# A change to a kernel

A Trainium2 kernel in raw Bass. Each change is traced through the code before it is run; then its result is given, and at the end why.

## The inputs

From the reference program:

~~~python
kernel_name = 'mk_lm_tower_d1_tok_ids1024_r4_ae53a8'
~~~

The reference program's inputs, by name, type and shape:

~~~text
x: int32 [16, 128]
mask_BS_i1_0: int32 [16, 128]
L0_tok_emb: float32 [28, 256]
L0_tok_pca_lookup: float32 [28, 20]
L0_tok_proj_w: float32 [20, 256]
L0_tok_proj_b: float32 [256]
L0_tok_fus_w: float32 [512, 256]
L0_tok_fus_b: float32 [256]
L0_tok_ln_g: float32 [256]
L0_tok_ln_b: float32 [256]
L0_attn_Wq: float32 [256, 256]
L0_attn_Wv: float32 [256, 256]
L0_attn_q_norm_w: float32 [16, 16]
L0_attn_v_norm_w: float32 [16, 16]
L0_ffn_w1: float32 [1024, 256]
L0_ffn_conv_w: float32 [1024, 1, 3]
L0_ffn_conv_b: float32 [1024]
L0_ffn_w2: float32 [256, 1024]
~~~

## The kernel

This version passes the check below. Parts that the changes do not touch are left out, as marked.

~~~python
import concourse.bass as bass
from concourse import mybir
from contextlib import ExitStack
F32 = mybir.dt.float32
F16 = mybir.dt.float16
I32 = mybir.dt.int32
I8 = mybir.dt.int8
ALU = mybir.AluOpType
ACT = mybir.ActivationFunctionType
AX = mybir.AxisListType
B, T, D = 16, 128, 256
V, PCA = 28, 20
NH, DH = 16, 16
HID = 1024
U = 2
NP = B // U
KC = D // 128
NJ = HID // 128
C = T // 2
NG = 4
EPS = 1e-5
RMS_EPS = 1e-8
XS = 256.0
QMAX = 127.0
ROUND = 1.5 * 2.0 ** 23
def lm_tower_kernel(nc, ids, mask, embT, pcaT, projwT, projb, fusw, fusb, ln_g, ln_b,
                    wqT, wvT, qw, vw, w1T, convw, convb, w2T, out):
    ctx = ExitStack()
    with ctx:
        def sb(name, shape, dt=F32):
            return ctx.enter_context(nc.sbuf_tensor(name, shape, dt))
        def pb(name):
            return ctx.enter_context(nc.psum_tensor(name, [128, 512], F32))
        def sem(name):
            return ctx.enter_context(nc.semaphore(name))
# ... lines 36 to 68 left out
        cw_x = sb("cw_x", [128, NJ, 3])
        cb_s = sb("cb_s", [128, NJ])
# ... lines 71 to 76 left out
        parity = sb("parity", [128, 2])
# ... lines 78 to 83 left out
        sq_junk = sb("sq_junk", [128, D])
        ssf = sb("ssf", [128, U])
# ... lines 86 to 88 left out
        mv1 = sb("mv1", [128, U, 2])
        var1 = sb("var1", [128, U])
        rstd1 = sb("rstd1", [128, U])
        X = sb("X", [128, U, D])
        XT = sb("XT", [128, KC, U, T])
        KM = sb("KM", [128, KC * U * 2, 2, C])
        QT = sb("QT", [128, KC, U, T])
        QP = sb("QP", [128, KC * U, NG, T])
        Qsq = sb("Qsq", [128, KC, U, T])
        Vsq = sb("Vsq", [128, U * D])
        ss = sb("ss", [128, 64])
        ssv = sb("ssv", [128, 64])
        sneg = sb("sneg", [128, 64])
        rsq = sb("rsq", [128, 64])
        rr = sb("rr", [128, 64])
        Vn = sb("Vn", [128, U, D])
        VD = sb("VD", [128, U, 2, D])
        BD = sb("BD", [128, U * KC, 128])
        ST = [sb(f"ST{k}", [128, 512]) for k in range(KC)]
# ... lines 108 to 119 left out
        adeq = sb("adeq", [128, U])
        xq8 = sb("xq8", [128, U, D], I8)
        xs = sb("xs", [128, 2, U, D], F16)
        xsT = sb("xsT", [128, 2 * U * KC * 128], F16)
        xsT_v = xsT[:, :].rearrange("p (h u k t) -> p h u k t", h=2, u=U, k=KC)
        hid = sb("hid", [128, NJ, U, T])
        mx = sb("mx", [128, 2, U * T])
        mx1 = sb("mx1", [128, U * T])
        hmax = sb("hmax", [128, U])
        hmc = sb("hmc", [128, U])
# ... lines 130 to 132 left out
        rb = sb("rb", [128, U * T])
        hq = sb("hq", [128, NJ, U, T], F16)
        y = sb("y", [128, U, D])
        PA = [pb("PA0"), pb("PA1")]
        PS = [pb("PS0"), pb("PS1")]
        PO = pb("PO")
        HB = [pb("PH0"), pb("PH1")]
        PY = pb("PY")
        def hidps(j):
            return HB[j % 2][:, 0:U * T]
        def stream(g, u):
            return h[:, bass.ds(g * (U * D) + u * D, D)]
        hid_f = hid[:, :, :, :].rearrange("p j u t -> p (j u t)")
        hq_f = hq[:, :, :, :].rearrange("p j u t -> p (j u t)")
        ld_ids, ld_tab, ld_tab2, ld_att, ld_w1, ld_w2, ld_small = (sem(n) for n in (
            "ld_ids", "ld_tab", "ld_tab2", "ld_att", "ld_w1", "ld_w2", "ld_small"))
        pool_c = sem("pool_c")
# ... lines 150 to 157 left out
        fused_ps, ssf_ok, rstd0_v, rstd0_ok = sem("fused_ps"), sem("ssf_ok"), sem("rstd0_v"), sem("rstd0_ok")
        h1_ok, bn1_ok, mv1_ok, rstd1_v, rstd1_ok = (sem(n) for n in (
            "h1_ok", "bn1_ok", "mv1_ok", "rstd1_v", "rstd1_ok"))
        bn1_seen, bn2_seen, sp_seen = sem("bn1_seen"), sem("bn2_seen"), sem("sp_seen")
        x_ok, xt_ps, xt_ok, km_ok = sem("x_ok"), sem("xt_ps"), sem("xt_ok"), sem("km_ok")
        qt_ps, v_ps, qt_ok, qsq_ok, vsq_ok = sem("qt_ps"), sem("v_ps"), sem("qt_ok"), sem("qsq_ok"), sem("vsq_ok")
        ssq_ps, ss_ok = sem("ssq_ps"), sem("ss_ok")
        rr_c = sem("rr_c")
        qp_ok, vn_ok, vd_ok = sem("qp_ok"), sem("vn_ok"), sem("vd_ok")
        state_ps, bd_ok, s_ps, st_ok, av_ps = sem("state_ps"), sem("bd_ok"), sem("s_ps"), sem("st_ok"), sem("av_ps")
        o1_ok, o2_ok, h2_ok = sem("o1_ok"), sem("o2_ok"), sem("h2_ok")
# ... lines 169 to 171 left out
        xq_ok, xs_hi, xs_ok, xst_ps, xst_ok = (sem(n) for n in ("xq_ok", "xs_hi", "xs_ok", "xst_ps", "xst_ok"))
        h_ps, tap1_ok, tap0_ok, conv_ok, silu_ok = (sem(n) for n in (
            "h_ps", "tap1_ok", "tap0_ok", "conv_ok", "silu_ok"))
        mx_c, mx_ok, mt_ps = sem("mx_c"), sem("mx_ok"), sem("mt_ps")
        b_c = sem("b_c")
        rb_ps, rb_ok, hs_ok, hq_ok, y_ps, y_ok, out_done = (sem(n) for n in (
            "rb_ps", "rb_ok", "hs_ok", "hq_ok", "y_ps", "y_ok", "out_done"))
        def wait(eng, s, value):
            if not (isinstance(value, int) and value <= 0):
                eng.wait_ge(s, value)
        def pipeline(eng, step):
            def pair(n):
                return n if 0 <= n < NP else None
            for n in range(3):
                step(pair(n), pair(n - 1), pair(n - 2), pair(n - 3))
            with eng.Fori(3, NP) as n:
                step(n, n - 1, n - 2, n - 3)
            for n in range(NP, NP + 3):
                step(pair(n), pair(n - 1), pair(n - 2), pair(n - 3))
        def on(stage, g, *part):
            if g is not None:
                stage(g, *part)
        block = ctx.enter_context(nc.Block())
# ... lines 195 to 217 left out
            def features(g):
                wait(sp, fused_ps, 2 * g)
                sp.sem_inc(sp_seen, 1)
                if isinstance(g, int) and g == 0:
                    wait(sp, feat_ok, 128)
                sp.dma_start(feat_p[:, :], feat[:, bass.ds(g * (U * T), U * T)]).then_inc(featp_ok, 16)
# ... lines 224 to 243 left out
            def store(g):
                wait(sp, y_ok, g + 1)
                sp.dma_start(out[bass.ds(g * U, U), :, :].rearrange("b t d -> t b d"),
                             y[:, :, :]).then_inc(out_done, 16)
            def step(a, b, c, d):
                on(features, a)
                on(spread_q, a)
                on(store, d)
                on(spread_v, a)
# ... lines 253 to 255 left out
        def _(pool):
# ... lines 257 to 275 left out
            def inv_root0(g):
                wait(pool, ssf_ok, 2 * g + 2)
                wait(pool, h1_ok, 2 * g)
                nc.gpsimd.tensor_tensor(var0[:, :], ssf[:, :], epsf[:, :], ALU.add).then_inc(rstd0_v, 1)
                wait(pool, rstd0_v, g + 1)
                nc.gpsimd.tensor_tensor(rstd0[:, :], var0[:, :], neghalf[:, 0:U], ALU.pow).then_inc(rstd0_ok, 1)
            def inv_root1(g):
                wait(pool, mv1_ok, 2 * g + 2)
                wait(pool, x_ok, g)
                nc.gpsimd.tensor_tensor(var1[:, :], mv1[:, :, 1], epsf[:, :], ALU.add).then_inc(rstd1_v, 1)
                wait(pool, rstd1_v, g + 1)
                nc.gpsimd.tensor_tensor(rstd1[:, :], var1[:, :], neghalf[:, 0:U], ALU.pow).then_inc(rstd1_ok, 1)
# ... lines 288 to 297 left out
            def inv_root2(g):
# ... lines 299 to 301 left out
                wait(pool, rstd2_v, g + 1)
                nc.gpsimd.tensor_tensor(rstd2[:, :], var2[:, :], neghalf[:, 0:U], ALU.pow).then_inc(rstd2_ok, 1)
            def quantise(g, c):
                if c == 0:
                    wait(pool, rb_ok, g + 1)
                part = hid[:, 2 * c:2 * c + 2, :, :].rearrange("p j u t -> p j (u t)")
                nc.gpsimd.tensor_tensor(part, part, rb[:, None, :].to_broadcast([128, 2, U * T]), ALU.mult
                                        ).then_inc(hs_ok, 1)
            def step(a, b, c, d):
                on(quantise, d, 0)
                on(quantise, d, 1)
                on(inv_root0, a)
                on(quantise, d, 2)
                on(inv_root1, a)
                on(quantise, d, 3)
                on(residual, b)
                on(inv_root2, b)
            pipeline(pool, step)
        @block.scalar
        def _(act):
            for dst, src in ((embT_s[:, :, :], embT.rearrange("(k p) v -> p k v", p=128)),
# ... lines 323 to 330 left out
            act.wait_ge(pf_ps, 1)
            nc.scalar.activation(pf_s[:, :], PA[0][0:PCA, 0:D], ACT.Copy).then_inc(pf_ok, 1)
            act.wait_ge(pool_c, 8)
            nc.scalar.activation(ident16[:, :], ident[:, :], ACT.Copy).then_inc(pf_ok, 1)
            def squares0(g):
                for u in range(U):
                    wait(act, fused_ps, 2 * g + u + 1)
                    wait(act, rstd0_v, g)
                    wait(act, ssf_ok, 2 * g + u)
                    nc.scalar.activation(sq_junk[:, :], PA[u][:, 0:D], ACT.Square, scale=D ** -0.5,
                                         accum_out=ssf[:, u:u + 1]).then_inc(ssf_ok, 1)
            def take_xt(g):
                wait(act, xt_ps, g + 1)
                wait(act, v_ps, g)
                wait(act, km_ok, g)
                nc.scalar.activation(XT[:, :, :, :].rearrange("p k u t -> p (k u t)"), PA[0][:, :],
                                     ACT.Copy).then_inc(xt_ok, 1)
            def take_q(g):
                if isinstance(g, int) and g == 0:
                    wait(act, ld_att, 64)
                wait(act, qt_ps, g + 1)
                wait(act, qp_ok, 64 * g)
                wait(act, av_ps, 4 * g)
                for k in range(KC):
                    ins = nc.scalar.activation(QT[:, k, :, :].rearrange("p u t -> p (u t)"),
                                               PA[1][:, k * U * T:(k + 1) * U * T], ACT.Copy,
                                               scale=qw_s[:, k:k + 1])
                ins.then_inc(qt_ok, 1)
                wait(act, ssq_ps, g)
                nc.scalar.activation(Qsq[:, :, :, :].rearrange("p k u t -> p (k u t)"), PA[1][:, :],
                                     ACT.Square, scale=DH ** -0.5).then_inc(qsq_ok, 1)
            def square_v(g):
                wait(act, v_ps, g + 1)
                wait(act, ss_ok, 2 * g)
                nc.scalar.activation(Vsq[:, :], PA[0][:, :], ACT.Square, scale=DH ** -0.5).then_inc(vsq_ok, 1)
            def take_xs(g):
                wait(act, xst_ps, g + 1)
                wait(act, h_ps, 8 * g)
                nc.scalar.activation(xsT[:, :], PS[0][:, :].bitcast(F16), ACT.Copy).then_inc(xst_ok, 1)
            def tap1(g, j):
                if isinstance(g, int) and g == 0 and j == 0:
                    wait(act, w_ok, 3)
                wait(act, hq_ok, 4 * g + j // 2 - 3)
                wait(act, h_ps, 8 * g + j + 1)
                nc.scalar.activation(hid[:, j, :, :].rearrange("p u t -> p (u t)"), hidps(j), ACT.Identity,
                                     bias=cb_s[:, j:j + 1], scale=cw_x[:, j, 1:2]).then_inc(tap1_ok, 1)
            def silu(g, c):
                wait(act, conv_ok, 8 * g + 2 * c + 2)
                part = hid_f[:, c * 512:(c + 1) * 512]
                nc.scalar.activation(part, part, ACT.Silu).then_inc(silu_ok, 1)
            def take_rb(g):
                wait(act, rb_ps, g + 1)
                nc.scalar.activation(rb[:, :], PY[:, 256:512], ACT.Copy).then_inc(rb_ok, 1)
            w_junk = hid_f[:, :]
            def weight_sums():
                act.wait_ge(ld_w1, 16)
                nc.scalar.activation(w_junk, w1_s[:, :], ACT.Abs, accum_out=wabs[:, 0:1]).then_inc(wabs_ok, 1)
                act.wait_ge(ld_w2, 16)
                act.wait_ge(wabs_ok, 1)
                nc.scalar.activation(w_junk, w2_s[:, :], ACT.Abs, accum_out=wabs[:, 1:2]).then_inc(wabs_ok, 1)
            def step(a, b, c, d):
                on(take_rb, d)
                on(tap1, c, 0)
                on(squares0, a)
                on(tap1, c, 1)
                on(tap1, c, 2)
                on(tap1, c, 3)
                on(silu, c, 0)
                on(take_xt, a)
                on(tap1, c, 4)
                on(tap1, c, 5)
                on(silu, c, 1)
                on(take_q, a)
                on(square_v, a)
                if isinstance(a, int) and a == 0:
                    weight_sums()
                on(tap1, c, 6)
                on(tap1, c, 7)
                on(silu, c, 2)
                on(silu, c, 3)
                on(take_xs, b)
            pipeline(act, step)
        @block.tensor
        def _(pe):
# ... lines 415 to 437 left out
            def transpose_x(g):
                wait(pe, x_ok, g + 1)
                for k in range(KC):
                    for u in range(U):
                        at = (k * U + u) * T
                        ins = nc.tensor.transpose(PA[0][:, at:at + T], X[:, u, k * 128:(k + 1) * 128], ident[:, :])
                ins.then_inc(xt_ps, 1)
            def project(g):
                if isinstance(g, int) and g == 0:
                    wait(pe, ld_att, 64)
                wait(pe, xt_ok, g + 1)
                wait(pe, h1_ok, 2 * g + 2)
                for m in range(KC):
                    for k in range(KC):
                        ins = nc.tensor.matmul(PA[1][:, m * U * T:(m + 1) * U * T],
                                               wq_s[:, k, m * 128:(m + 1) * 128],
                                               XT[:, k, :, :].rearrange("p u t -> p (u t)"),
                                               start=(k == 0), stop=(k == KC - 1))
                ins.then_inc(qt_ps, 1)
                for u in range(U):
                    for k in range(KC):
                        ins = nc.tensor.matmul(PA[0][:, u * D:(u + 1) * D], XT[:, k, u, :], wv_s[:, k, :],
                                               start=(k == 0), stop=(k == KC - 1))
                ins.then_inc(v_ps, 1)
# ... lines 462 to 546 left out
            def down(g):
                if isinstance(g, int) and g == 0:
                    wait(pe, w_ok, 2)
                wait(pe, hq_ok, 4 * g + 4)
                for u in range(U):
                    for j in range(NJ):
                        ins = nc.tensor.matmul(PY[:, u * D:(u + 1) * D], hq[:, j, u, :], w2q[:, j, :],
                                               start=(j == 0), stop=(j == NJ - 1))
                ins.then_inc(y_ps, 1)
            def weight_sums():
                pe.wait_ge(wabs_ok, 2)
                nc.tensor.matmul(PY[:, 0:2], ones[:, :], wabs[:, :], start=True, stop=True).then_inc(wsum_ps, 1)
            def step(a, b, c, d):
                on(scores, b, 0, 0)
                on(scores, b, 0, 1)
                on(state, b)
                on(spread_scale, d)
                on(fuse, a)
                on(attend, b, 0, 0)
                on(scores, b, 1, 0)
                on(hidden, c, 0)
                on(hidden, c, 1)
                on(attend, b, 0, 1)
                on(scores, b, 1, 1)
                on(hidden, c, 2)
                on(attend, b, 1, 0)
                on(attend, b, 1, 1)
                on(hidden, c, 3)
                on(transpose_x, a)
                on(hidden, c, 4)
                on(down, d)
                on(project, a)
                on(hidden, c, 5)
                on(hidden, c, 6)
                on(sum_q, a)
                on(hidden, c, 7)
                if isinstance(a, int) and a == 0:
                    weight_sums()
                on(turn_max, c)
                on(transpose_xs, b)
            pipeline(pe, step)
        @block.vector
        def _(dve):
# ... lines 590 to 600 left out
            def seqs(t):
                return t[:, :].rearrange("p (b t) -> p b t", b=4)
# ... lines 603 to 638 left out
            dve.wait_ge(dve_c, 18)
            dve.wait_ge(ld_tab2, 32)
            nc.vector.tensor_tensor(table[:, D:2 * D], table[:, 0:D], lng_b[:, :], ALU.mult).then_inc(tab_ok, 1)
            def ternary_weights():
                dve.wait_ge(wsum_ps, 1)
                nc.vector.tensor_scalar(wmean[:, :], PY[:, 0:2], 1.0 / (D * HID), 1e-5, ALU.mult, ALU.max
                                        ).then_inc(dve_c, 1)
                dve.wait_ge(dve_c, 19)
                nc.vector.reciprocal(winv[:, :], wmean[:, :]).then_inc(dve_c, 1)
                dve.wait_ge(dve_c, 20)
                dve.wait_ge(ld_small, 32)
                w1q_f = w1q[:, :, :].rearrange("p k n -> p (k n)")
                w2q_f = w2q[:, :, :].rearrange("p j n -> p (j n)")
                nc.vector.tensor_scalar(w8[:, :], w1_s[:, :], winv[:, 0:1], None, ALU.mult).then_inc(dve_c, 1)
                dve.wait_ge(dve_c, 21)
                nc.vector.tensor_scalar(w1q_f, w8[:, :], 1.0, -1.0, ALU.min, ALU.max).then_inc(w_ok, 1)
                dve.wait_ge(w_ok, 1)
                nc.vector.tensor_scalar(w8[:, :], w2_s[:, :], winv[:, 1:2], None, ALU.mult).then_inc(dve_c, 1)
                dve.wait_ge(dve_c, 22)
                nc.vector.tensor_scalar(w2q_f, w8[:, :], 1.0, -1.0, ALU.min, ALU.max).then_inc(w_ok, 1)
                nc.vector.tensor_scalar(cw_x[:, :, :].rearrange("p j n -> p (j n)"),
                                        cw_s[:, :, :].rearrange("p j n -> p (j n)"),
                                        wmean[:, 0:1], 1.0 / XS, ALU.mult, ALU.mult).then_inc(w_ok, 1)
            def embed(g):
                wait(dve, rstd0_ok, g + 1)
                for u in range(U):
                    nc.vector.scalar_tensor_tensor(out=stream(g, u), in0=PA[u][:, D:2 * D], scalar=rstd0[:, u:u + 1],
                                                   in1=lnb_b[:, :], op0=ALU.mult, op1=ALU.add).then_inc(h1_ok, 1)
                wait(dve, h1_ok, 2 * g + 2)
                dve.sem_inc(bn1_seen, 1)
                for u in range(U):
                    nc.vector.bn_stats(bst[:, u, :], stream(g, u)).then_inc(bn1_ok, 1)
                wait(dve, rstd1_v, g)
                for u in range(U):
                    wait(dve, bn1_ok, 2 * g + u + 1)
                    dve.sem_inc(bn1_seen, 1)
                    nc.vector.bn_aggr(mv1[:, u, :], bst[:, u, :]).then_inc(mv1_ok, 1)
            def normalise(g):
                wait(dve, rstd1_ok, g + 1)
                wait(dve, state_ps, g)
                for u in range(U):
                    ins = nc.vector.tensor_scalar(X[:, u, :], stream(g, u), mv1[:, u, 0:1], rstd1[:, u:u + 1],
                                                  ALU.subtract, ALU.mult)
                ins.then_inc(x_ok, 1)
            def split_parity(g):
                wait(dve, xt_ok, g + 1)
                wait(dve, s_ps, 4 * g)
                for r in range(2):
                    ins = nc.vector.tensor_scalar(KM[:, :, r, :],
                                                  XT[:, :, :, :].rearrange("p k u (b m) -> p (k u b) m", b=2),
                                                  parity[:, r:r + 1], None, ALU.mult)
                ins.then_inc(km_ok, 1)
            def sums(g):
                wait(dve, vsq_ok, g + 1)
                nc.vector.tensor_reduce(ss[:, 32:64], Vsq[:, :].rearrange("p (n e) -> p n e", e=DH),
                                        AX.X, ALU.add).then_inc(ss_ok, 1)
                wait(dve, ssq_ps, g + 1)
                nc.vector.tensor_copy(ss[:, 0:32], PA[1][:, 0:32]).then_inc(ss_ok, 1)
            def inv_roots_qv(g):
                wait(dve, ss_ok, 2 * g + 2)
                wait(dve, o1_ok, g)
                nc.vector.tensor_scalar(ssv[:, :], ss[:, :], RMS_EPS, None, ALU.add).then_inc(rr_c, 1)
                wait(dve, rr_c, 12 * g + 1)
                nc.vector.tensor_scalar(sneg[:, :], ssv[:, :], -0.5, None, ALU.mult).then_inc(rr_c, 1)
                nc.vector.tensor_scalar(rr[:, :].bitcast(I32), ssv[:, :].bitcast(I32), -0.5, float(0x5F3759DF),
                                        ALU.mult, ALU.add).then_inc(rr_c, 1)
                for n in range(3):
                    wait(dve, rr_c, 12 * g + 3 + 3 * n)
                    nc.vector.tensor_tensor(rsq[:, :], rr[:, :], rr[:, :], ALU.mult).then_inc(rr_c, 1)
                    wait(dve, rr_c, 12 * g + 4 + 3 * n)
                    nc.vector.tensor_tensor(rsq[:, :], rsq[:, :], sneg[:, :], ALU.mult).then_inc(rr_c, 1)
                    wait(dve, rr_c, 12 * g + 5 + 3 * n)
                    nc.vector.scalar_tensor_tensor(out=rr[:, :], in0=rsq[:, :], scalar=1.5, in1=rr[:, :],
                                                   op0=ALU.add, op1=ALU.mult).then_inc(rr_c, 1)
            def scale_v(g):
                wait(dve, rr_c, 12 * g + 12)
                wait(dve, vd_ok, 64 * g)
                nc.vector.tensor_tensor(Vn[:, :, :].rearrange("p u (n e) -> p (u n) e", e=DH),
                                        PA[0][:, :].rearrange("p (n e) -> p n e", e=DH),
                                        rr[:, 32:64, None].to_broadcast([128, 32, DH]), ALU.mult).then_inc(vn_ok, 1)
# ... lines 719 to 742 left out
                    wait(dve, bn2_ok, 2 * g + u + 1)
                    dve.sem_inc(bn2_seen, 1)
                    nc.vector.bn_aggr(mv2[:, u, :], bst2[:, u, :]).then_inc(mv2_ok, 1)
            def quantise_x(g):
                wait(dve, rstd2_ok, g + 1)
                for u in range(U):
                    nc.vector.tensor_scalar(xn[:, u, :], stream(g, u), mv2[:, u, 0:1],
                                            rstd2[:, u:u + 1], ALU.subtract, ALU.mult).then_inc(xn_ok, 1)
                wait(dve, xn_ok, 2 * g + 2)
                nc.vector.tensor_reduce(amax[:, :], xn[:, :, :], AX.X, ALU.max, apply_absolute_value=True
                                        ).then_inc(a_c, 1)
                wait(dve, a_c, 5 * g + 1)
                nc.vector.tensor_scalar(amc[:, :], amax[:, :], 1e-5, None, ALU.max).then_inc(a_c, 1)
                wait(dve, a_c, 5 * g + 2)
                nc.vector.reciprocal(ainv[:, :], amc[:, :]).then_inc(a_c, 1)
                nc.vector.tensor_scalar(adeq[:, :], amc[:, :], 1.0 / QMAX, XS, ALU.mult, ALU.mult).then_inc(a_c, 1)
                wait(dve, a_c, 5 * g + 4)
                nc.vector.tensor_scalar(ascale[:, :], ainv[:, :], QMAX, None, ALU.mult).then_inc(a_c, 1)
                wait(dve, a_c, 5 * g + 5)
                for u in range(U):
                    nc.vector.tensor_scalar(xq8[:, u, :], xn[:, u, :], ascale[:, u:u + 1], None, ALU.mult
                                            ).then_inc(xq_ok, 1)
                wait(dve, xst_ps, g)
                for u in range(U):
                    wait(dve, xq_ok, 2 * g + u + 1)
                    nc.vector.tensor_scalar(xs[:, 0, u, :], xq8[:, u, :], adeq[:, u:u + 1], None, ALU.mult
                                            ).then_inc(xs_hi, 1)
                for u in range(U):
                    wait(dve, xs_hi, 2 * g + u + 1)
                    nc.vector.scalar_tensor_tensor(out=xs[:, 1, u, :], in0=xq8[:, u, :], scalar=adeq[:, u:u + 1],
                                                   in1=xs[:, 0, u, :], op0=ALU.mult, op1=ALU.subtract
                                                   ).then_inc(xs_ok, 1)
            def conv(g, j):
                wait(dve, tap1_ok, 8 * g + j + 1)
                ps = hidps(j).rearrange("p (u t) -> p u t", u=U)
                nc.vector.scalar_tensor_tensor(out=hid[:, j, :, 1:T], in0=ps[:, :, 0:T - 1], scalar=cw_x[:, j, 0:1],
                                               in1=hid[:, j, :, 1:T], op0=ALU.mult, op1=ALU.add).then_inc(tap0_ok, 1)
                wait(dve, tap0_ok, 8 * g + j + 1)
                nc.vector.scalar_tensor_tensor(out=hid[:, j, :, 0:T - 1], in0=ps[:, :, 1:T], scalar=cw_x[:, j, 2:3],
                                               in1=hid[:, j, :, 0:T - 1], op0=ALU.mult, op1=ALU.add
                                               ).then_inc(conv_ok, 1)
            def hid_max(g, c):
                wait(dve, silu_ok, 4 * g + 2 * c + 2)
                if c == 0:
                    wait(dve, mx_ok, g)
                nc.vector.tensor_reduce(mx[:, c, :],
                                        hid[:, 4 * c:4 * c + 4, :, :].rearrange("p j u t -> p (u t) j"),
                                        AX.X, ALU.max, apply_absolute_value=True).then_inc(mx_c, 1)
                if c == 1:
                    wait(dve, mx_c, 2 * g + 2)
                    wait(dve, mt_ps, g)
                    nc.vector.tensor_tensor(mx1[:, :], mx[:, 0, :], mx[:, 1, :], ALU.max).then_inc(mx_ok, 1)
            def hid_scales(g):
# ... lines 796 to 802 left out
                wait(dve, b_c, 5 * g + 3)
                nc.vector.tensor_scalar(hscale[:, :], hinv[:, :], QMAX, None, ALU.mult).then_inc(b_c, 1)
                nc.vector.tensor_scalar(hdeq[:, :], hmc[:, :], wmean[:, 1:2], 1.0 / QMAX, ALU.mult, ALU.mult
                                        ).then_inc(b_c, 1)
            def round_hid(g, c):
                wait(dve, hs_ok, 4 * g + c + 1)
                if c == 0:
                    wait(dve, y_ps, g)
                nc.vector.tensor_scalar(hq_f[:, c * 512:(c + 1) * 512], hid_f[:, c * 512:(c + 1) * 512],
                                        ROUND, ROUND, ALU.add, ALU.subtract).then_inc(hq_ok, 1)
            def finish(g):
                wait(dve, y_ps, g + 1)
                wait(dve, b_c, 5 * g + 5)
                wait(dve, out_done, 16 * g)
                for u in range(U):
                    ins = nc.vector.scalar_tensor_tensor(
                        out=y[:, u, :], in0=PY[:, u * D:(u + 1) * D], scalar=hdeq[:, u:u + 1],
                        in1=stream(g, u), op0=ALU.mult, op1=ALU.add)
                ins.then_inc(y_ok, 1)
            def step(a, b, c, d):
                on(mask_scores, b, 0, 0)
                on(mask_scores, b, 0, 1)
                on(mask_state, b)
                on(round_hid, d, 0)
                on(mask_scores, b, 1, 0)
                on(round_hid, d, 1)
                on(conv, c, 0)
                on(mask_scores, b, 1, 1)
                on(embed, a)
                on(round_hid, d, 2)
                on(conv, c, 1)
                on(conv, c, 2)
                on(scale_out, b)
                on(round_hid, d, 3)
                on(conv, c, 3)
                on(normalise, a)
                on(conv, c, 4)
                on(moments2, b)
                on(split_parity, a)
                on(conv, c, 5)
                on(hid_max, c, 0)
                on(finish, d)
                on(quantise_x, b)
                on(conv, c, 6)
                on(sums, a)
                on(inv_roots_qv, a)
                on(scale_v, a)
                on(conv, c, 7)
                if isinstance(a, int) and a == 0:
                    ternary_weights()
                on(hid_max, c, 1)
                on(hid_scales, c)
            pipeline(dve, step)
_INS = ["ids", "mask", "embT", "pcaT", "projwT", "projb", "fusw", "fusb", "ln_g", "ln_b",
        "wqT", "wvT", "qw", "vw", "w1T", "convw", "convb", "w2T"]
def kernel(x, mask_BS_i1_0, L0_tok_emb, L0_tok_pca_lookup, L0_tok_proj_w, L0_tok_proj_b, L0_tok_fus_w,
# ... lines 859 to 880 left out
    for name in _INS:
        arr = np.ascontiguousarray(data[name])
        arrays[f"in_{name}_dram"] = arr
        args.append(nc.dram_tensor(f"in_{name}_dram", arr.shape, mybir.dt.from_np(arr.dtype),
                                   kind="ExternalInput").ap())
    args.append(nc.dram_tensor("out_0_dram", (B, T, D), F32, kind="ExternalOutput").ap())
# ... lines 887 to 890 left out
~~~

## The check

Each version is built for the chip and then run in the instruction-level simulator with its race detector on. The run must end, and the outputs must be finite and agree with the reference within bounds. A version can fail by a data race, a semaphore race, a deadlock, NaN or inf, wrong values, a read of memory that it has not written, or a refusal by the build. The simulator fills memory that was never written with NaN and refuses most reads of bytes that still belong to an earlier tile.

## Change 1, to the kernel above

~~~diff
--- before.py
+++ after.py
@@ -89,6 +89,7 @@
         mv1 = sb("mv1", [128, U, 2])
         var1 = sb("var1", [128, U])
         rstd1 = sb("rstd1", [128, U])
+        shift1 = sb("shift1", [128, U])
         X = sb("X", [128, U, D])
         XT = sb("XT", [128, KC, U, T])
         KM = sb("KM", [128, KC * U * 2, 2, C])
@@ -123,6 +124,8 @@
         xsT = sb("xsT", [128, 2 * U * KC * 128], F16)
         xsT_v = xsT[:, :].rearrange("p (h u k t) -> p h u k t", h=2, u=U, k=KC)
         hid = sb("hid", [128, NJ, U, T])
+        tap = sb("tap", [128, 2, 2, U, T])
+        hs = sb("hs", [128, NJ, U, T])
         mx = sb("mx", [128, 2, U * T])
         mx1 = sb("mx1", [128, U * T])
         hmax = sb("hmax", [128, U])
@@ -143,6 +146,7 @@
         def stream(g, u):
             return h[:, bass.ds(g * (U * D) + u * D, D)]
         hid_f = hid[:, :, :, :].rearrange("p j u t -> p (j u t)")
+        hs_f = hs[:, :, :, :].rearrange("p j u t -> p (j u t)")
         hq_f = hq[:, :, :, :].rearrange("p j u t -> p (j u t)")
         ld_ids, ld_tab, ld_tab2, ld_att, ld_w1, ld_w2, ld_small = (sem(n) for n in (
             "ld_ids", "ld_tab", "ld_tab2", "ld_att", "ld_w1", "ld_w2", "ld_small"))
@@ -158,6 +162,7 @@
         fused_ps, ssf_ok, rstd0_v, rstd0_ok = sem("fused_ps"), sem("ssf_ok"), sem("rstd0_v"), sem("rstd0_ok")
         h1_ok, bn1_ok, mv1_ok, rstd1_v, rstd1_ok = (sem(n) for n in (
             "h1_ok", "bn1_ok", "mv1_ok", "rstd1_v", "rstd1_ok"))
+        shift1_ok, rnd_ok = sem("shift1_ok"), sem("rnd_ok")
         bn1_seen, bn2_seen, sp_seen = sem("bn1_seen"), sem("bn2_seen"), sem("sp_seen")
         x_ok, xt_ps, xt_ok, km_ok = sem("x_ok"), sem("xt_ps"), sem("xt_ok"), sem("km_ok")
         qt_ps, v_ps, qt_ok, qsq_ok, vsq_ok = sem("qt_ps"), sem("v_ps"), sem("qt_ok"), sem("qsq_ok"), sem("vsq_ok")
@@ -304,18 +309,28 @@
             def quantise(g, c):
                 if c == 0:
                     wait(pool, rb_ok, g + 1)
-                part = hid[:, 2 * c:2 * c + 2, :, :].rearrange("p j u t -> p j (u t)")
-                nc.gpsimd.tensor_tensor(part, part, rb[:, None, :].to_broadcast([128, 2, U * T]), ALU.mult
+                wait(pool, hq_ok, 4 * g + c - 3)
+                nc.gpsimd.tensor_tensor(hs[:, 2 * c:2 * c + 2, :, :].rearrange("p j u t -> p j (u t)"),
+                                        hid[:, 2 * c:2 * c + 2, :, :].rearrange("p j u t -> p j (u t)"),
+                                        rb[:, None, :].to_broadcast([128, 2, U * T]), ALU.mult
                                         ).then_inc(hs_ok, 1)
+            def add_tap(g, c):
+                wait(pool, conv_ok, 8 * g + 2 * c + 2)
+                part = hid[:, 2 * c:2 * c + 2, :, 1:T]
+                nc.gpsimd.tensor_tensor(part, part, tap[:, c % 2, :, :, 0:T - 1], ALU.add).then_inc(tap0_ok, 1)
             def step(a, b, c, d):
                 on(quantise, d, 0)
+                on(add_tap, c, 0)
                 on(quantise, d, 1)
                 on(inv_root0, a)
                 on(quantise, d, 2)
+                on(add_tap, c, 1)
                 on(inv_root1, a)
                 on(quantise, d, 3)
                 on(residual, b)
+                on(add_tap, c, 2)
                 on(inv_root2, b)
+                on(add_tap, c, 3)
             pipeline(pool, step)
         @block.scalar
         def _(act):
@@ -332,17 +347,29 @@
             nc.scalar.activation(pf_s[:, :], PA[0][0:PCA, 0:D], ACT.Copy).then_inc(pf_ok, 1)
             act.wait_ge(pool_c, 8)
             nc.scalar.activation(ident16[:, :], ident[:, :], ACT.Copy).then_inc(pf_ok, 1)
-            def squares0(g):
-                for u in range(U):
-                    wait(act, fused_ps, 2 * g + u + 1)
-                    wait(act, rstd0_v, g)
-                    wait(act, ssf_ok, 2 * g + u)
-                    nc.scalar.activation(sq_junk[:, :], PA[u][:, 0:D], ACT.Square, scale=D ** -0.5,
-                                         accum_out=ssf[:, u:u + 1]).then_inc(ssf_ok, 1)
+            def squares0(g, u):
+                wait(act, fused_ps, 2 * g + u + 1)
+                wait(act, rstd0_v, g)
+                wait(act, ssf_ok, 2 * g + u)
+                nc.scalar.activation(sq_junk[:, :], PA[u][:, 0:D], ACT.Square, scale=D ** -0.5,
+                                     accum_out=ssf[:, u:u + 1]).then_inc(ssf_ok, 1)
+            def normalise(g):
+                wait(act, shift1_ok, g + 1)
+                wait(act, state_ps, g)
+                for u in range(U):
+                    ins = nc.scalar.activation(X[:, u, :], stream(g, u), ACT.Identity,
+                                               bias=shift1[:, u:u + 1], scale=rstd1[:, u:u + 1])
+                ins.then_inc(x_ok, 1)
+            def split_parity(g):
+                wait(act, xt_ps, g + 1)
+                wait(act, s_ps, 4 * g)
+                for r in range(2):
+                    ins = nc.scalar.activation(KM[:, :, r, :], PA[0][:, :].rearrange("p (n m) -> p n m", m=C),
+                                               ACT.Copy, scale=parity[:, r:r + 1])
+                ins.then_inc(km_ok, 1)
             def take_xt(g):
                 wait(act, xt_ps, g + 1)
                 wait(act, v_ps, g)
-                wait(act, km_ok, g)
                 nc.scalar.activation(XT[:, :, :, :].rearrange("p k u t -> p (k u t)"), PA[0][:, :],
                                      ACT.Copy).then_inc(xt_ok, 1)
             def take_q(g):
@@ -356,6 +383,8 @@
                                                PA[1][:, k * U * T:(k + 1) * U * T], ACT.Copy,
                                                scale=qw_s[:, k:k + 1])
                 ins.then_inc(qt_ok, 1)
+            def square_q(g):
+                wait(act, qt_ps, g + 1)
                 wait(act, ssq_ps, g)
                 nc.scalar.activation(Qsq[:, :, :, :].rearrange("p k u t -> p (k u t)"), PA[1][:, :],
                                      ACT.Square, scale=DH ** -0.5).then_inc(qsq_ok, 1)
@@ -363,21 +392,38 @@
                 wait(act, v_ps, g + 1)
                 wait(act, ss_ok, 2 * g)
                 nc.scalar.activation(Vsq[:, :], PA[0][:, :], ACT.Square, scale=DH ** -0.5).then_inc(vsq_ok, 1)
+            def xs_high(g, u):
+                wait(act, xq_ok, 2 * g + u + 1)
+                wait(act, xst_ps, g)
+                nc.scalar.activation(xs[:, 0, u, :], xq8[:, u, :], ACT.Copy, scale=adeq[:, u:u + 1]
+                                     ).then_inc(xs_hi, 1)
             def take_xs(g):
                 wait(act, xst_ps, g + 1)
                 wait(act, h_ps, 8 * g)
                 nc.scalar.activation(xsT[:, :], PS[0][:, :].bitcast(F16), ACT.Copy).then_inc(xst_ok, 1)
-            def tap1(g, j):
+            def taps(g, j):
                 if isinstance(g, int) and g == 0 and j == 0:
                     wait(act, w_ok, 3)
-                wait(act, hq_ok, 4 * g + j // 2 - 3)
                 wait(act, h_ps, 8 * g + j + 1)
+                wait(act, hs_ok, 4 * g + j // 2 - 3)
                 nc.scalar.activation(hid[:, j, :, :].rearrange("p u t -> p (u t)"), hidps(j), ACT.Identity,
-                                     bias=cb_s[:, j:j + 1], scale=cw_x[:, j, 1:2]).then_inc(tap1_ok, 1)
+                                     bias=cb_s[:, j:j + 1], scale=cw_x[:, j, 1:2])
+                wait(act, tap0_ok, 4 * g + j // 2 - 1)
+                nc.scalar.activation(tap[:, j // 2 % 2, j % 2, :, :].rearrange("p u t -> p (u t)"), hidps(j),
+                                     ACT.Copy, scale=cw_x[:, j, 0:1]).then_inc(tap1_ok, 1)
             def silu(g, c):
-                wait(act, conv_ok, 8 * g + 2 * c + 2)
+                wait(act, tap0_ok, 4 * g + c + 1)
                 part = hid_f[:, c * 512:(c + 1) * 512]
                 nc.scalar.activation(part, part, ACT.Silu).then_inc(silu_ok, 1)
+            def round_hid(g, c):
+                wait(act, hs_ok, 4 * g + c + 1)
+                part = hs_f[:, c * 512:(c + 1) * 512]
+                nc.scalar.activation(part, part, ACT.Copy, bias=ROUND).then_inc(rnd_ok, 1)
+                if c == 0:
+                    wait(act, y_ps, g)
+                wait(act, rnd_ok, 4 * g + c + 1)
+                nc.scalar.activation(hq_f[:, c * 512:(c + 1) * 512], part, ACT.Copy, bias=-ROUND
+                                     ).then_inc(hq_ok, 1)
             def take_rb(g):
                 wait(act, rb_ps, g + 1)
                 nc.scalar.activation(rb[:, :], PY[:, 256:512], ACT.Copy).then_inc(rb_ok, 1)
@@ -390,24 +436,34 @@
                 nc.scalar.activation(w_junk, w2_s[:, :], ACT.Abs, accum_out=wabs[:, 1:2]).then_inc(wabs_ok, 1)
             def step(a, b, c, d):
                 on(take_rb, d)
-                on(tap1, c, 0)
-                on(squares0, a)
-                on(tap1, c, 1)
-                on(tap1, c, 2)
-                on(tap1, c, 3)
+                on(taps, c, 0)
+                on(squares0, a, 0)
+                on(squares0, a, 1)
+                on(taps, c, 1)
+                on(round_hid, d, 0)
+                on(taps, c, 2)
+                on(round_hid, d, 1)
                 on(silu, c, 0)
+                on(taps, c, 3)
+                on(round_hid, d, 2)
+                on(normalise, a)
+                on(round_hid, d, 3)
+                on(silu, c, 1)
+                on(taps, c, 4)
                 on(take_xt, a)
-                on(tap1, c, 4)
-                on(tap1, c, 5)
-                on(silu, c, 1)
+                on(split_parity, a)
+                on(taps, c, 5)
                 on(take_q, a)
+                on(silu, c, 2)
+                on(square_q, a)
                 on(square_v, a)
                 if isinstance(a, int) and a == 0:
                     weight_sums()
-                on(tap1, c, 6)
-                on(tap1, c, 7)
-                on(silu, c, 2)
+                on(taps, c, 6)
+                on(taps, c, 7)
                 on(silu, c, 3)
+                on(xs_high, b, 0)
+                on(xs_high, b, 1)
                 on(take_xs, b)
             pipeline(act, step)
         @block.tensor
@@ -442,7 +498,7 @@
                         at = (k * U + u) * T
                         ins = nc.tensor.transpose(PA[0][:, at:at + T], X[:, u, k * 128:(k + 1) * 128], ident[:, :])
                 ins.then_inc(xt_ps, 1)
-            def project(g):
+            def project_q(g):
                 if isinstance(g, int) and g == 0:
                     wait(pe, ld_att, 64)
                 wait(pe, xt_ok, g + 1)
@@ -454,6 +510,8 @@
                                                XT[:, k, :, :].rearrange("p u t -> p (u t)"),
                                                start=(k == 0), stop=(k == KC - 1))
                 ins.then_inc(qt_ps, 1)
+            def project_v(g):
+                wait(pe, km_ok, g + 1)
                 for u in range(U):
                     for k in range(KC):
                         ins = nc.tensor.matmul(PA[0][:, u * D:(u + 1) * D], XT[:, k, u, :], wv_s[:, k, :],
@@ -575,7 +633,8 @@
                 on(transpose_x, a)
                 on(hidden, c, 4)
                 on(down, d)
-                on(project, a)
+                on(project_q, a)
+                on(project_v, a)
                 on(hidden, c, 5)
                 on(hidden, c, 6)
                 on(sum_q, a)
@@ -664,6 +723,7 @@
                 for u in range(U):
                     nc.vector.scalar_tensor_tensor(out=stream(g, u), in0=PA[u][:, D:2 * D], scalar=rstd0[:, u:u + 1],
                                                    in1=lnb_b[:, :], op0=ALU.mult, op1=ALU.add).then_inc(h1_ok, 1)
+            def moments1(g):
                 wait(dve, h1_ok, 2 * g + 2)
                 dve.sem_inc(bn1_seen, 1)
                 for u in range(U):
@@ -673,41 +733,34 @@
                     wait(dve, bn1_ok, 2 * g + u + 1)
                     dve.sem_inc(bn1_seen, 1)
                     nc.vector.bn_aggr(mv1[:, u, :], bst[:, u, :]).then_inc(mv1_ok, 1)
-            def normalise(g):
+            def shift(g):
                 wait(dve, rstd1_ok, g + 1)
-                wait(dve, state_ps, g)
-                for u in range(U):
-                    ins = nc.vector.tensor_scalar(X[:, u, :], stream(g, u), mv1[:, u, 0:1], rstd1[:, u:u + 1],
-                                                  ALU.subtract, ALU.mult)
-                ins.then_inc(x_ok, 1)
-            def split_parity(g):
-                wait(dve, xt_ok, g + 1)
-                wait(dve, s_ps, 4 * g)
-                for r in range(2):
-                    ins = nc.vector.tensor_scalar(KM[:, :, r, :],
-                                                  XT[:, :, :, :].rearrange("p k u (b m) -> p (k u b) m", b=2),
-                                                  parity[:, r:r + 1], None, ALU.mult)
-                ins.then_inc(km_ok, 1)
-            def sums(g):
+                wait(dve, x_ok, g)
+                nc.vector.scalar_tensor_tensor(out=shift1[:, :], in0=mv1[:, :, 0], scalar=-1.0, in1=rstd1[:, :],
+                                               op0=ALU.mult, op1=ALU.mult).then_inc(shift1_ok, 1)
+            def sum_v(g):
                 wait(dve, vsq_ok, g + 1)
                 nc.vector.tensor_reduce(ss[:, 32:64], Vsq[:, :].rearrange("p (n e) -> p n e", e=DH),
                                         AX.X, ALU.add).then_inc(ss_ok, 1)
+            def take_sums(g):
                 wait(dve, ssq_ps, g + 1)
                 nc.vector.tensor_copy(ss[:, 0:32], PA[1][:, 0:32]).then_inc(ss_ok, 1)
-            def inv_roots_qv(g):
-                wait(dve, ss_ok, 2 * g + 2)
-                wait(dve, o1_ok, g)
-                nc.vector.tensor_scalar(ssv[:, :], ss[:, :], RMS_EPS, None, ALU.add).then_inc(rr_c, 1)
-                wait(dve, rr_c, 12 * g + 1)
-                nc.vector.tensor_scalar(sneg[:, :], ssv[:, :], -0.5, None, ALU.mult).then_inc(rr_c, 1)
-                nc.vector.tensor_scalar(rr[:, :].bitcast(I32), ssv[:, :].bitcast(I32), -0.5, float(0x5F3759DF),
-                                        ALU.mult, ALU.add).then_inc(rr_c, 1)
-                for n in range(3):
-                    wait(dve, rr_c, 12 * g + 3 + 3 * n)
+            def inv_roots_qv(g, n):
+                if n == 0:
+                    wait(dve, ss_ok, 2 * g + 2)
+                    wait(dve, o1_ok, g)
+                    nc.vector.tensor_scalar(ssv[:, :], ss[:, :], RMS_EPS, None, ALU.add).then_inc(rr_c, 1)
+                    nc.vector.tensor_scalar(sneg[:, :], ss[:, :], -0.5, -0.5 * RMS_EPS, ALU.mult, ALU.add
+                                            ).then_inc(rr_c, 1)
+                    wait(dve, rr_c, 12 * g + 1)
+                    nc.vector.tensor_scalar(rr[:, :].bitcast(I32), ssv[:, :].bitcast(I32), -0.5, float(0x5F3759DF),
+                                            ALU.mult, ALU.add).then_inc(rr_c, 1)
+                else:
+                    wait(dve, rr_c, 12 * g + 3 * n)
                     nc.vector.tensor_tensor(rsq[:, :], rr[:, :], rr[:, :], ALU.mult).then_inc(rr_c, 1)
-                    wait(dve, rr_c, 12 * g + 4 + 3 * n)
+                    wait(dve, rr_c, 12 * g + 3 * n + 1)
                     nc.vector.tensor_tensor(rsq[:, :], rsq[:, :], sneg[:, :], ALU.mult).then_inc(rr_c, 1)
-                    wait(dve, rr_c, 12 * g + 5 + 3 * n)
+                    wait(dve, rr_c, 12 * g + 3 * n + 2)
                     nc.vector.scalar_tensor_tensor(out=rr[:, :], in0=rsq[:, :], scalar=1.5, in1=rr[:, :],
                                                    op0=ALU.add, op1=ALU.mult).then_inc(rr_c, 1)
             def scale_v(g):
@@ -743,14 +796,16 @@
                     wait(dve, bn2_ok, 2 * g + u + 1)
                     dve.sem_inc(bn2_seen, 1)
                     nc.vector.bn_aggr(mv2[:, u, :], bst2[:, u, :]).then_inc(mv2_ok, 1)
-            def quantise_x(g):
+            def normalise2(g):
                 wait(dve, rstd2_ok, g + 1)
                 for u in range(U):
                     nc.vector.tensor_scalar(xn[:, u, :], stream(g, u), mv2[:, u, 0:1],
                                             rstd2[:, u:u + 1], ALU.subtract, ALU.mult).then_inc(xn_ok, 1)
+            def maxima_x(g):
                 wait(dve, xn_ok, 2 * g + 2)
                 nc.vector.tensor_reduce(amax[:, :], xn[:, :, :], AX.X, ALU.max, apply_absolute_value=True
                                         ).then_inc(a_c, 1)
+            def scales_x(g):
                 wait(dve, a_c, 5 * g + 1)
                 nc.vector.tensor_scalar(amc[:, :], amax[:, :], 1e-5, None, ALU.max).then_inc(a_c, 1)
                 wait(dve, a_c, 5 * g + 2)
@@ -758,29 +813,22 @@
                 nc.vector.tensor_scalar(adeq[:, :], amc[:, :], 1.0 / QMAX, XS, ALU.mult, ALU.mult).then_inc(a_c, 1)
                 wait(dve, a_c, 5 * g + 4)
                 nc.vector.tensor_scalar(ascale[:, :], ainv[:, :], QMAX, None, ALU.mult).then_inc(a_c, 1)
+            def quantise_x(g):
                 wait(dve, a_c, 5 * g + 5)
                 for u in range(U):
                     nc.vector.tensor_scalar(xq8[:, u, :], xn[:, u, :], ascale[:, u:u + 1], None, ALU.mult
                                             ).then_inc(xq_ok, 1)
-                wait(dve, xst_ps, g)
-                for u in range(U):
-                    wait(dve, xq_ok, 2 * g + u + 1)
-                    nc.vector.tensor_scalar(xs[:, 0, u, :], xq8[:, u, :], adeq[:, u:u + 1], None, ALU.mult
-                                            ).then_inc(xs_hi, 1)
-                for u in range(U):
-                    wait(dve, xs_hi, 2 * g + u + 1)
-                    nc.vector.scalar_tensor_tensor(out=xs[:, 1, u, :], in0=xq8[:, u, :], scalar=adeq[:, u:u + 1],
-                                                   in1=xs[:, 0, u, :], op0=ALU.mult, op1=ALU.subtract
-                                                   ).then_inc(xs_ok, 1)
+            def xs_low(g, u):
+                wait(dve, xs_hi, 2 * g + u + 1)
+                nc.vector.scalar_tensor_tensor(out=xs[:, 1, u, :], in0=xq8[:, u, :], scalar=adeq[:, u:u + 1],
+                                               in1=xs[:, 0, u, :], op0=ALU.mult, op1=ALU.subtract
+                                               ).then_inc(xs_ok, 1)
             def conv(g, j):
                 wait(dve, tap1_ok, 8 * g + j + 1)
-                ps = hidps(j).rearrange("p (u t) -> p u t", u=U)
-                nc.vector.scalar_tensor_tensor(out=hid[:, j, :, 1:T], in0=ps[:, :, 0:T - 1], scalar=cw_x[:, j, 0:1],
-                                               in1=hid[:, j, :, 1:T], op0=ALU.mult, op1=ALU.add).then_inc(tap0_ok, 1)
-                wait(dve, tap0_ok, 8 * g + j + 1)
-                nc.vector.scalar_tensor_tensor(out=hid[:, j, :, 0:T - 1], in0=ps[:, :, 1:T], scalar=cw_x[:, j, 2:3],
-                                               in1=hid[:, j, :, 0:T - 1], op0=ALU.mult, op1=ALU.add
-                                               ).then_inc(conv_ok, 1)
+                nc.vector.scalar_tensor_tensor(out=hid[:, j, :, 0:T - 1],
+                                               in0=hidps(j).rearrange("p (u t) -> p u t", u=U)[:, :, 1:T],
+                                               scalar=cw_x[:, j, 2:3], in1=hid[:, j, :, 0:T - 1],
+                                               op0=ALU.mult, op1=ALU.add).then_inc(conv_ok, 1)
             def hid_max(g, c):
                 wait(dve, silu_ok, 4 * g + 2 * c + 2)
                 if c == 0:
@@ -804,12 +852,6 @@
                 nc.vector.tensor_scalar(hscale[:, :], hinv[:, :], QMAX, None, ALU.mult).then_inc(b_c, 1)
                 nc.vector.tensor_scalar(hdeq[:, :], hmc[:, :], wmean[:, 1:2], 1.0 / QMAX, ALU.mult, ALU.mult
                                         ).then_inc(b_c, 1)
-            def round_hid(g, c):
-                wait(dve, hs_ok, 4 * g + c + 1)
-                if c == 0:
-                    wait(dve, y_ps, g)
-                nc.vector.tensor_scalar(hq_f[:, c * 512:(c + 1) * 512], hid_f[:, c * 512:(c + 1) * 512],
-                                        ROUND, ROUND, ALU.add, ALU.subtract).then_inc(hq_ok, 1)
             def finish(g):
                 wait(dve, y_ps, g + 1)
                 wait(dve, b_c, 5 * g + 5)
@@ -823,31 +865,36 @@
                 on(mask_scores, b, 0, 0)
                 on(mask_scores, b, 0, 1)
                 on(mask_state, b)
-                on(round_hid, d, 0)
+                on(conv, c, 0)
+                on(conv, c, 1)
                 on(mask_scores, b, 1, 0)
-                on(round_hid, d, 1)
-                on(conv, c, 0)
+                on(conv, c, 2)
                 on(mask_scores, b, 1, 1)
                 on(embed, a)
-                on(round_hid, d, 2)
-                on(conv, c, 1)
-                on(conv, c, 2)
+                on(moments1, a)
+                on(conv, c, 3)
                 on(scale_out, b)
-                on(round_hid, d, 3)
-                on(conv, c, 3)
-                on(normalise, a)
+                on(shift, a)
                 on(conv, c, 4)
                 on(moments2, b)
-                on(split_parity, a)
                 on(conv, c, 5)
                 on(hid_max, c, 0)
                 on(finish, d)
+                on(normalise2, b)
+                on(maxima_x, b)
+                on(scales_x, b)
                 on(quantise_x, b)
                 on(conv, c, 6)
-                on(sums, a)
-                on(inv_roots_qv, a)
+                on(sum_v, a)
+                on(take_sums, a)
+                on(inv_roots_qv, a, 0)
+                on(xs_low, b, 0)
+                on(inv_roots_qv, a, 1)
+                on(xs_low, b, 1)
+                on(inv_roots_qv, a, 2)
+                on(conv, c, 7)
+                on(inv_roots_qv, a, 3)
                 on(scale_v, a)
-                on(conv, c, 7)
                 if isinstance(a, int) and a == 0:
                     ternary_weights()
                 on(hid_max, c, 1)
~~~

### Trace

1. The diff, hunk by hunk.
 - Buffers: `shift1` [128,2], `tap` [128,2,2,U,T], `hs` [128,NJ,U,T], view `hs_f`.
 - Semaphores: `shift1_ok`, `rnd_ok`.
 - Pool: `quantise` writes `hs` instead of `hid`; new `add_tap` adds `tap` into `hid` and counts `tap0_ok`; new pool order.
 - Scalar: `squares0` per u; `normalise` and `split_parity` arrive; `take_xt` loses its `km_ok` wait; `square_q` is cut from `take_q`; `xs_high` arrives; `tap1` becomes `taps`; `silu` waits on `tap0_ok`; `round_hid` arrives in two activations; new order.
 - Tensor: `project` is split, and `project_v` waits on `km_ok`.
 - Vector: `moments1`, `shift`, `sum_v`, `take_sums`, `inv_roots_qv(g, n)`, `normalise2`, `maxima_x`, `scales_x`, `quantise_x` and `xs_low` are split out; `conv` loses the left tap; `round_hid` leaves; new order.

2. `shift1`, rows of pair 0. `shift` waits `rstd1_ok >= 1`, then writes -mean*rstd; `normalise` waits `shift1_ok >= 1` and computes stream*rstd1+shift1, which equals (x-mean)*rstd. Rewriting `shift1` waits `x_ok >= g`, and `inv_root1` rewrites `rstd1` only after `x_ok >= g`. The variance of `mv1` is guarded by `rstd1_v`, and its mean is read by `shift` on the vector queue ahead of the next pair's `bn_stats`, whose `bn1_ok` the next `bn_aggr` waits for. The chain closes.

3. Does losing `km_ok` in `take_xt` expose a buffer? `split_parity` now reads `PA[0]`, not `XT`, so `XT` has only tensor readers and `v_ps >= g` covers the last of them. `PA[0]` is next overwritten by `project_v`, which waits `km_ok >= g+1`; `take_xt` precedes `split_parity` on the scalar queue, and the Trainium skill's TensorE page gives ScalarE as strict FIFO. `project_q` writes `PA[1]` only after `h1_ok >= 2g+2`. KM layout: `PA[0]` columns are (k u t), and `m=C` gives n = 512/64 = 8 = KC*U*2, so it matches `KM[:, :, r, :]`.

4. Tap slots and counts. `taps(g, j)` writes `tap[:, j // 2 % 2, ...]` after `tap0_ok >= 4g + j//2 - 1`. For g=0: j=4 needs 1, which is `add_tap(0,0)`, the earlier user of slot 0; j=6 needs 2, which is `add_tap(0,1)`. `add_tap(g,c)` waits `conv_ok >= 8g+2c+2`, so both columns have their centre and right taps in `hid` and their left products in `tap` (`tap1_ok` preceded each conv). `silu(g,c)` waits `tap0_ok >= 4g+c+1`. Numbers agree. The pool operands are all SBUF, so the rule that GpSimd cannot reach PSUM is kept.

5. `hs` and `hid` reuse. `quantise(g,c)` waits `hq_ok >= 4g+c-3`, meaning `round_hid(g-1,c)` has finished its second read of `hs`. `taps(g,j)` overwrites `hid` after `hs_ok >= 4(g-1)+j//2+1`, so the pool read of that chunk is over. `round_hid` adds ROUND in fp32, waits `rnd_ok`, then subtracts it, which is the same rounding as before. These close.

6. `inv_roots_qv` counts: part 0 adds 3, parts 1 to 3 add 3 each, 12 in all. Part 1 waits 12g+3, part 3 waits 12g+9, and `scale_v` waits 12g+12. `sneg` is now -0.5*ss - 0.5*RMS_EPS, the same value. Closed.

7. Queue order, step n=0 (a=0): only `a` stages run. Scalar does `squares0`, `normalise`, `take_xt`, `split_parity`, `take_q`, `square_q`, `square_v`, `weight_sums`; vector does `embed`, `moments1`, `shift`, then the sums and roots. Each supplier stands ahead of its waiter. Step n=1 (a=1, b=0, c absent): scalar reaches `xs_high(0,0)` after `square_v(1)`; vector reaches `xs_low(0,0)` after `inv_roots_qv(1,0)`. `xs_high(0,0)` needs `xq_ok >= 1`, given by `quantise_x(0)` earlier on the vector queue. `silu` and `conv` are absent because c is None. No cycle shows here.

8. Step n=2 (a=2, b=1, c=0) is the first step with b and c both present. First half: scalar `taps(0,0..3)` feed `conv(0,0..3)`, `add_tap(0,0)` and `add_tap(0,1)` follow on the pool, and `silu(0,0)` and `silu(0,1)` can go. `normalise(2)` needs `shift(2)`, which stands after `conv(0,3)`, fed by `taps(0,3)` ahead of `normalise` on scalar. `hidden(0,4)` comes after `transpose_x(2)`, which needs that `normalise`. `taps(0,5)` follows `split_parity(2)`, which frees `project_v(2)` ahead of `hidden(0,5)`. The printed orders agree so far.

9. Second half of step n=2: does the tail order of scalar agree with that of vector? Scalar prints `on(taps, c, 7)`, `on(silu, c, 3)`, `on(xs_high, b, 0)`. Vector prints `on(inv_roots_qv, a, 0)`, `on(xs_low, b, 0)`, `on(inv_roots_qv, a, 1)`, `on(xs_low, b, 1)`, `on(inv_roots_qv, a, 2)`, `on(conv, c, 7)`.
 - `silu(0,3)` waits `tap0_ok >= 4`. The fourth increment is `add_tap(0,3)`.
 - `add_tap(0,3)` waits `conv_ok >= 8`. The eighth increment is `conv(0,7)`.
 - `conv(0,7)` is behind `xs_low(1,0)` on the vector queue.
 - `xs_low(1,0)` waits `xs_hi >= 3`. Pair 0 gave 2; the third is `xs_high(1,0)`.
 - `xs_high(1,0)` is behind `silu(0,3)` on the scalar queue.
 The ring is closed.

10. Can anything break that ring? `xs_hi` is incremented only in `xs_high`, since the vector line that used to increment it is deleted. `tap0_ok` moved from `conv` to `add_tap` alone, four per pair, so at n=2 it cannot reach 4 by other means. `conv_ok` is incremented once per `conv`, and `conv(0,0..6)` gives 7. A wait on a queue holds everything after it on that queue, so `xs_high` cannot overtake `silu`. Before the change the high part ran on vector itself, and `silu` needed only `conv`, so no such ring existed. The left-out lines (`hidden`, `sum_q`, `residual` and others) can only add waits to it.

11. Other places, briefly. `finish(d)` follows `hid_max(c,0)`, which needs `silu(c,1)`, a scalar entry well ahead. The deadlock does not depend on them. New storage is 8 KiB for `hs`, 4 KiB for `tap` and a few bytes; the total cannot be formed because declarations are left out. The `Copy` activations with float bias and per-partition scale, and `Identity` with pointer bias, have the operand forms that the ScalarE page of the Trainium skill allows.

12. Weighing: steps 2 to 6 leave no race or wrong value, and a space refusal is only an unmeasurable possibility. Step 9 is certain on every schedule and is met at the third pass, in the prologue, before any output is stored. The forecast is a stop with scalar in `silu(0,3)`, pool in `add_tap(0,3)` and vector in `xs_low(1,0)`, each waiting on the next.

Verdict before the run: it deadlocks (chance of passing: 3 in 100).

### Result

The version deadlocked.

~~~text
DeadlockException: Deadlock detected!
simulate(): machine quiescent with 23 timeline(s) still parked — deadlock:
  core 0 I-1173: parked on SemWait { wait: SyncWait { sync_type: semaphore, id: 175, ant_name: Some("mx_ok"), wait_mode: sem_ge_imm, wait_value: Some(1), wait_reg: None }, receive_overhead_ns: 29 }
  core 0 I-128: parked on SemWait { wait: SyncWait { sync_type: semaphore, id: 148, ant_name: Some("vn_ok"), wait_mode: sem_ge_imm, wait_value: Some(3), wait_reg: None }, receive_overhead_ns: 0 }
  core 0 I-1921: parked on SemWait { wait: SyncWait { sync_type: semaphore, id: 165, ant_name: Some("xs_hi"), wait_mode: sem_ge_imm, wait_value: Some(3), wait_reg: None }, receive_overhead_ns: 7 }
[cut]
~~~

## Trying a fix

Step 9 found this ring: the message parks `xs_hi` at 3 in `xs_low(1,0)`, while `mx_ok` at 1 and `vn_ok` at 3 are downstream. The list is cut after these. `xs_high` must precede `silu(c,3)`; placing it after `taps(c,7)` keeps vector's interleaving.

~~~diff
--- before.py
+++ after.py
@@ -462,7 +462,7 @@
                 on(taps, c, 6)
                 on(taps, c, 7)
-                on(silu, c, 3)
                 on(xs_high, b, 0)
                 on(xs_high, b, 1)
+                on(silu, c, 3)
                 on(take_xs, b)
             pipeline(act, step)
~~~

`xs_high(b, u)` needs only `quantise_x(b)`, which precedes `conv(c, 6)` on vector, and the previous `xst_ps`. Vector then passes both `xs_low` calls and reaches `conv(c, 7)`, whose `taps(c, 7)` already stands ahead on scalar; `add_tap(c, 3)` and `silu(c, 3)` follow. No count or storage changes. The remaining risk is a race or a second ring, through left-out waits, that the early stop hid; the printed chains show neither. Chance of passing: 85 in 100.

The patched version stopped with an error in the simulator.

~~~text
ValueError: sem-ge-reg wait on semaphore #181 (hq_ok) compares with register Pool_tmp_273 = -3, which the hardware reads as unsigned 4294967293. A wait value must be between 0 and 2147483647.
~~~

### A second try, on top of the first

The deadlock is gone: pool reaches `Fori(3, NP)` only after `add_tap(0,3)`, hence after `conv(0,7)`; another fault now shows. `step(n, n - 1, n - 2, n - 3)` gives `quantise` a register g = 0 at n=3. Its added line `wait(pool, hq_ok, 4 * g + c - 3)` then compares with -3, and would with -2 and -1 for c=1 and 2. `wait` drops non-positive values only when they are Python ints. The scalar lines in `taps` with -3 and -1 see g >= 1 in the loop, so they stay positive. The repair must protect `hs` without a negative bound. One wait for 4g under `c == 0` covers all chunks of pair g-1, and queue order holds the later chunks behind it.

~~~diff
--- before.py
+++ after.py
@@ -310,5 +310,5 @@
                 if c == 0:
                     wait(pool, rb_ok, g + 1)
-                wait(pool, hq_ok, 4 * g + c - 3)
+                    wait(pool, hq_ok, 4 * g)
                 nc.gpsimd.tensor_tensor(hs[:, 2 * c:2 * c + 2, :, :].rearrange("p j u t -> p j (u t)"),
                                         hid[:, 2 * c:2 * c + 2, :, :].rearrange("p j u t -> p j (u t)"),
~~~

At g = 0 the bound is 0 and passes; later it asks for the four `round_hid` chunks of pair g-1. Those precede `take_rb(g)` on scalar, whose `rb_ok` is already awaited, so the stronger count adds no ring. Chunks of pair g are counted only after `quantise(g, 0)`, behind this wait. No storage changes. The steady loop has not run yet, so a race or another loop-only fault through left-out lines could still show. Chance of passing: 85 in 100.

The patched version passed the check.

The run confirms the swap and the new `hq_ok` bound together. The swap alone stopped with the `hq_ok` error, the bound alone was not run, and the patched version was not run on a chip. Both cure. The 4g wait gives up no overlap: `rb_ok` already puts `quantise(g, 0)` behind `round_hid(g-1, 3)`. The first try's "`xs_high` must precede `silu(c,3)`" is too strong: moving `conv(c,7)` ahead of `xs_low(b,0)` would also open the ring.

## Why change 1 failed

The rule of the first fault, from the code: a wait holds all later work on its own queue. Before the change vector wrote the high part itself, and `silu` needed only `conv`, so the split of the stage between two queues is what made the order matter. The Trainium skill's hang page lists an unsatisfiable set of semaphore waits as a cause of hangs, so a chip would hang too.

The second fault was hidden by the first. The bound `4 * g + c - 3` is below zero for pair 0 where c is 0, 1 or 2. The helper `wait` can skip it for a Python int, but in the `Fori` body it becomes a register value that the hardware reads as unsigned, so no count there would satisfy it. Before the change the `hq_ok` bound with that offset stood in `tap1`, a stage of c, and c is at least 1 inside the loop. The change gave the offset to `quantise`, a stage of d, and d starts the loop at 0.

The trace in hindsight. The forecast was right. Step 9 decided it, and its recount holds. Step 8 treated `hidden` by its printed place only, and step 10 rested on left-out lines only being able to add waits; the result bears both out at this pass. The space total left open in step 11 is settled: the version built and ran in the simulator. Step 5 closed the reuse of `hs` without asking what its bound becomes when g is a register holding 0, and step 12 took from it that steps 2 to 6 leave nothing wrong; the first try's forecast, which saw no change of count as needed, missed it as well. The other places closed in steps 2 to 6 lie partly beyond the stop. The simulator pass of the patched version supports them, with the new bound in `quantise`; no chip run shows them.

To carry over. When one stage is split between two in-order queues, trace the first pass where that stage and the other stages on those queues meet (here b and c, with d still absent) and follow each new wait to its supplier's place on the other queue, through any third engine, until it ends or returns to the start. Then evaluate each new bound at the smallest pair number that its stage takes inside the loop, where the number is a register and a negative bound is not skipped.
